# Causal multi-head attention followed by a top-2 mixture-of-experts layer

A Trainium2 kernel in raw Bass, and a series of changes to it. Each change is traced through the code, then its result is given.

In the attention part every engine runs its own `iteration(i, h, even)` through `schedule`, and each pair (i, h) advances groups, a group being one half of the heads of one batch. PE computes the scores of a group twice in three calls, u = 0 to 2: into `s1` for the row maxima and, transposed, into `s2` for the exponentials; both tensors hold two PSUM banks. The vector engine reduces `s1` into `negmax` and builds `qs`, `ks` and `km`, GPSIMD builds `qm`, the scalar engine fills `pk1` and `pk0` from `s2`, and PE weighs the values with them. Counting semaphores such as `s1_ps`, `max_ready`, `s2_ps` and `exp_ready` order the engines, with thresholds computed from the group number g. A second part runs the expert matmuls over rows scattered by expert and mixes the two results of each row.

## The inputs

The reference program's inputs, by name, type and shape:

~~~text
L0_attn_x: float32 [32, 256, 128]
L0_attn_W_Q: float32 [128, 128]
L0_attn_W_K: float32 [128, 128]
L0_attn_W_V: float32 [128, 128]
L0_attn_W_O: float32 [128, 128]
L0_ffn_ln_w: float32 [128]
L0_ffn_Wg: float32 [128, 8]
L0_ffn_bg: float32 [8]
L0_ffn_W1a: float32 [8, 128, 512]
L0_ffn_b1a: float32 [8, 512]
L0_ffn_W1b: float32 [8, 128, 512]
L0_ffn_b1b: float32 [8, 512]
L0_ffn_W2: float32 [8, 512, 128]
L0_ffn_b2: float32 [8, 128]
~~~

## The kernel

This version passes the check below. Parts that the changes do not touch are left out, as marked.

~~~python
import concourse.bass as bass
from concourse import mybir
from contextlib import ExitStack
def build_program(nc, x_in, wq_in, wk_in, wv_in, wo_in, const_f32, const_bf16, ln_w_in, wg_in, bg_in, w1a_in, b1_in,
                  w1b_in, w2_in, b2_in, route_f32, route_bf16, empty_in, result_rows_in, out):
    fp32 = mybir.dt.float32
    fp32r = mybir.dt.float32r
    bf16 = mybir.dt.bfloat16
    i32, u32 = mybir.dt.int32, mybir.dt.uint32
    ALU = mybir.AluOpType
    ACT = mybir.ActivationFunctionType
    AX = mybir.AxisListType
    P = 128
    NB, S, D = x_in.shape
    H, HD = 16, 8
    NT = S // P
    NC, NG = 4, 4
    TILES = NB * NT
    EPS = 1e-5
    RMS_EPS = 2.0 ** -23
    E, _, F = w1a_in.shape
    FC = F // P
    CHUNK = 4 * P
    SLOT_TILES = 2 * TILES * P // CHUNK + E - 1
    REGION = TILES * P // CHUNK + 1
    EMPTY_TILES = SLOT_TILES - 2 * TILES * P // CHUNK
    RT = 2 * NT
    QT = 4
    END_LINKS = 17
    QUADS = TILES // QT
    ROW = D + 4
    QK_SCALE = float(HD) ** -0.5
    ctx = ExitStack()
    with ctx:
        def sb(name, shape, dt):
            return ctx.enter_context(nc.sbuf_tensor(name, shape, dt))
        def sem(name):
            return ctx.enter_context(nc.semaphore(name))
# ... lines 39 to 43 left out
        xs_dram = nc.dram_tensor("expert_inputs", [(E * REGION + EMPTY_TILES) * CHUNK, ROW], fp32, kind="Internal").ap()
        ys_dram = nc.dram_tensor("expert_outputs", [2 * TILES * P + (EMPTY_TILES + E) * CHUNK, D], fp32, kind="Internal").ap()
# ... lines 46 to 61 left out
        def wait(eng, semaphore, value):
            if not isinstance(value, int) or value > 0:
                eng.wait_ge(semaphore, value)
        with ExitStack() as part_a:
            def sba(name, shape, dt):
                return part_a.enter_context(nc.sbuf_tensor(name, shape, dt))
# ... lines 68 to 152 left out
            s1 = part_a.enter_context(nc.psum_tensor("s1", [P, 2, 512], fp32))
            s2 = part_a.enter_context(nc.psum_tensor("s2", [P, 2, 512], fp32))
            X = [part_a.enter_context(nc.psum_tensor(f"x{i}", [P, 512], fp32)) for i in range(4)]
# ... lines 156 to 177 left out
            split_done = sem("split_done")
            s1_ps = sem("s1_ps")
            max_ready = sem("max_ready")
            maxT_ps = sem("maxT_ps")
            max_hi = sem("max_hi")
            maxT_ready = sem("maxT_ready")
            max_placed = [sem(f"max_placed{p}") for p in range(2)]
            s2_ps = sem("s2_ps")
            exp_ready = sem("exp_ready")
            pv_ps = sem("pv_ps")
            oT_ready = sem("oT_ready")
# ... lines 189 to 195 left out
            FIRST, LAST = -2, NB + 4
            STEADY = 6
            HALVES = 2 * NB
            def schedule(eng, iteration):
                def step(i):
                    for h in range(2):
                        iteration(i, h, even=i % 2 == 0)
                for i in range(FIRST, STEADY):
                    step(i)
                with eng.Fori(STEADY, NB - 4, 2) as i:
                    for h in range(2):
                        iteration(i, h, even=True)
                    for h in range(2):
                        iteration(i + 1, h, even=False)
                for i in range(NB - 4, LAST):
                    step(i)
            def within(n):
                return not isinstance(n, int) or 0 <= n < NB
            def cap(value, limit):
                return min(value, limit) if isinstance(value, int) else value
            def as_rows(buffer):
                return buffer[:, 0:RT * 2 * ROW].rearrange("p (t a r) -> p t a r", t=RT, a=2)
            last_rows = (as_rows(pk0[:, :, :, :].rearrange("p c g s -> p (c g s)")),
                         as_rows(pk1[:, :, :, :, :].rearrange("p a c g s -> p (a c g s)")))
            def rows_and_slots(i):
                if isinstance(i, int) and i >= NB:
                    return last_rows[(i - NB) // 2], last_slots[(i - NB) // 2]
                return xrows, slot_now
            def picks_at(i, even):
                return even and (not isinstance(i, int) or 4 <= i < LAST)
            def sends_at(i, even):
                return not even and (not isinstance(i, int) or 5 <= i < LAST)
            def pair_of(i, h):
                return i + 1 + h, 1 - h, 2 * i + 3 + h
            block = part_a.enter_context(nc.Block())
            @block.sync
            def _(sp):
                def load_x(first_batch, batches, loaded):
                    sp.dma_start(xs[:, NT * first_batch:NT * (first_batch + batches), :],
                                 x_in[first_batch:first_batch + batches].rearrange("b (t p) d -> p (b t) d", p=P)
                                 ).then_inc(loaded, 16)
# ... lines 237 to 249 left out
                load_x(2, NB - 2, rest_loaded)
                for ab, src in enumerate((w1a_in, w1b_in)):
                    sp.dma_start(w1[:, :, ab, :], src.rearrange("e p f -> p e f")).then_inc(experts_loaded, 16)
                sp.dma_start(b1[:, :, :], b1_in).then_inc(experts_loaded, 16)
                sp.dma_start(xs_dram[E * REGION * CHUNK:, :], empty_in[E * CHUNK:, :]).then_inc(empty_filled, 16)
                def iteration(i, h, even):
                    n, p = i + h, 1 - h
                    if within(n):
                        g = 2 * i + 1 + h
                        buf = (0 if even else 1) if h == 0 else (1 if even else 0)
                        sp.wait_ge(qm_ready, g + 1)
                        sp.wait_ge(maxT_ready, g + 1)
                        for head in range(NG):
                            row = 32 * head + 28
                            sp.dma_start(qm[buf][row:row + 2, 2 * p:2 * p + 2, head, :].bitcast(fp32),
                                         maxT[2 * head:2 * head + 2, p, :].rearrange("a (c s) -> a c s", c=2).bitcast(fp32)
                                         ).then_inc(max_placed[p], 16)
# ... lines 267 to 273 left out
            def _(pool):
                def zero(buf):
                    return nc.gpsimd.memset(buf.bitcast(fp32), 0.0)
                def inverse_deviation(n):
                    pool.wait_ge(stats_ready, n + 1)
                    pool.sem_inc(turn_p, 1)
                    nc.gpsimd.tensor_scalar(var_eps[:, :], mean_var[:, :, 1], 1.0, EPS, ALU.mult,
                                            ALU.add).then_inc(var_ready, 1)
                    pool.wait_ge(var_ready, n + 1)
                    nc.gpsimd.tensor_tensor(rstd[:, :], var_eps[:, :], minus_half.to_broadcast([P, NT]),
                                            ALU.pow).then_inc(rstd_ready, 1)
                def masked_queries(i, h, even):
                    g = 2 * i + 2 + h
                    buf = 1 if even else 0
                    pool.wait_ge(stack_q, g + 1)
                    wait(pool, s2_ps, 3 * (g - 3))
                    pool.wait_ge(rstd_ready, cap(i + 3, NB))
                    if picks_at(i, even):
                        if h == 0:
                            pool.wait_ge(scale_ready, i - 2)
                            wait(pool, scattered, 64 * (i - 4))
                    if sends_at(i, even) and h == 1:
                        pool.wait_ge(scattered, 64 * (i - 4))
                    pool.sem_inc(turn_p, 1)
                    for head in range(NG):
                        last = nc.gpsimd.tensor_scalar(qm[buf][32 * head:32 * head + 32, 2 * h:2 * h + 2, head, :],
                                                       qs[32 * head:32 * head + 32, 2 * h:2 * h + 2, :].bitcast(fp32), 1.0,
                                                       0.0, ALU.mult, ALU.add)
                    last.then_inc(qm_ready, 1)
                def scale_group(i):
                    links = [0]
                    def link(instruction):
                        links[0] += 1
                        instruction.then_inc(dev_chain, 2)
                        pool.wait_ge(dev_chain, 6 * (i - 4) + 2 * links[0])
                    tt = nc.gpsimd.tensor_tensor
                    half = minus_half.to_broadcast([P, RT])
                    pool.wait_ge(mv_saved, i - 2)
                    wait(pool, xf_ready, i - 4)
                    pool.sem_inc(turn_p, 1)
                    link(nc.gpsimd.tensor_scalar(dev[0][:, :], var_now[:, :], 1.0, EPS, ALU.mult, ALU.add))
                    link(tt(dev[1][:, :], dev[0][:, :], half, ALU.pow))
                    link(tt(dev[2][:, :], dev[1][:, :], dev[1][:, :], ALU.mult))
                    link(tt(dev[3][:, :], dev[2][:, :], var_now[:, :], ALU.mult))
                    pool.sem_inc(turn_p, 1)
                    link(nc.gpsimd.tensor_scalar(dev[4][:, :], dev[3][:, :], 1.0, RMS_EPS, ALU.mult, ALU.add))
                    link(tt(dev[5][:, :], dev[4][:, :], half, ALU.pow))
                    assert links[0] == 6
                    tt(scale[:, :], dev[1][:, :], dev[5][:, :], ALU.mult).then_inc(scale_ready, 2)
                def send_rows(i, h):
                    rows, slots = rows_and_slots(i)
                    pool.wait_ge(slots_ready, i - 3)
                    pool.sem_inc(turn_p, 1)
                    for t in range(2 * h, 2 * h + 2):
                        for choice in range(2):
                            nc.gpsimd.indirect_dma_start(
                                xs_dram, bass.IndirectOffsetOnAxis(slots[:, choice, t:t + 1], 0),
                                rows[:, t, choice, :], None).then_inc(scattered, 16)
                def iteration(i, h, even):
                    if within(i + 1):
                        masked_queries(i, h, even)
                    wait(pool, qm_ready, cap(2 * i + 3 + h, HALVES))
                    if h == 1 and (not isinstance(i, int) or i + 3 < NB):
                        inverse_deviation(i + 3)
# ... lines 338 to 350 left out
                zero(qm[1][:, :, :, :])
                pool.wait_ge(w_loaded, 96)
                inverse_deviation(0)
                nc.gpsimd.memset(va[:, :, :, :, :].rearrange("p a t h e -> p (a t h e)"), 0.0).then_inc(zeroed, 1)
                pool.wait_ge(zeroed, 1)
                nc.gpsimd.memset(va[:, :, :, :, HD:HD + 1], 1.0).then_inc(zeroed, 1)
                schedule(pool, iteration)
            @block.scalar
            def _(act):
                def iteration(i, h, even):
                    par = 0 if even else 1
                    n_p, p_p, g_p = pair_of(i, h)
                    n_m, g_m = i + h, 2 * i + 1 + h
                    if within(n_m):
                        act.wait_ge(maxT_ps, g_m + 1)
                        wait(act, max_placed[1 - h], 64 * n_m)
                        nc.scalar.copy(maxT[:, 1 - h, :], X[2][0:8, :]).then_inc(maxT_ready, 1)
                    if within(n_p):
                        act.wait_ge(proj_k, g_p + 1)
                        wait(act, stack_k, g_p)
                        nc.scalar.copy(hi[:, 0, :, :].rearrange("p c s -> p (c s)"), X[1][:, :]).then_inc(hi_k, 1)
                    n_v, g_v = i - 1 + h, 2 * i - 1 + h
                    if within(n_v):
                        act.wait_ge(pv_ps, 2 * g_v + 2)
                        wait(act, oq_ps, 2 * (i - 2 + h))
                        nc.scalar.copy(oT[:, par if h else 1 - par, 2 * (1 - h):2 * (1 - h) + 2, :].rearrange("p c s -> p (c s)"),
                                       X[0][:, :]).then_inc(oT_ready, 1)
                    g = 2 * i + h
                    if within(i):
                        act.wait_ge(s2_ps, 3 * g + 1)
                        wait(act, pv_ps, 2 * g - 2)
                        nc.scalar.activation(pk1[:, h, :, :, :].rearrange("p c g q -> p c (g q)"), s2[:, :, :],
                                             ACT.Exp).then_inc(exp_ready, 1)
                    if h == 0 and within(i - 2):
                        act.wait_ge(onT_ps, i - 1)
                        nc.scalar.copy(onT[:, :], X[3][:, 0:S]).then_inc(onT_ready, 1)
                    if h == 1 and within(i + 1):
                        act.wait_ge(v_ps, i + 2)
                        nc.scalar.copy(va[:, 1 - par, :, :, 0:HD],
                                       X[3][:, S:2 * S].rearrange("p (t h d) -> p t h d", t=NT, h=H)).then_inc(v_ready, 1)
                    if within(n_p):
                        act.wait_ge(proj_q, g_p + 1)
                        wait(act, stack_q, g_p)
                        nc.scalar.copy(hi[:, 1, :, :].rearrange("p c s -> p (c s)"), X[2][:, :]).then_inc(hi_q, 1)
                    for u in (1, 2):
                        if within(i):
                            act.wait_ge(s2_ps, 3 * g + u + 1)
                            wait(act, pv_ps, 2 * g - 2 + u)
                            nc.scalar.activation(pk0[:, u - 1, :, :].rearrange("p (b h) q -> p b (h q)", b=2), s2[:, :, :],
                                                 ACT.Exp).then_inc(exp_ready, 1)
                    if h == 0 and within(i + 2):
                        act.wait_ge(xnT_ps, i + 3)
                        wait(act, v_ps, i + 1)
                        nc.scalar.copy(xnT[:, par, :], X[3][:, 0:S]).then_inc(xnT_ready, 1)
                    if h == 1 and picks_at(i, even):
                        act.wait_ge(xfT_ps, i - 2)
                        nc.scalar.copy(xfT[:, :], X[3][:, :]).then_inc(xfT_ready, 2)
                schedule(act, iteration)
            @block.vector
            def _(dve):
                tt, ts_, stt = nc.vector.tensor_tensor, nc.vector.tensor_scalar, nc.vector.scalar_tensor_tensor
                reduce = nc.vector.tensor_reduce
                def layer_stats(n):
                    for t in range(NT):
                        nc.vector.bn_stats(stats[:, t, :], xs[:, NT * n + t, :]).then_inc(bn, 1)
                    dve.wait_ge(bn, 2 * n + 2)
                    dve.sem_inc(turn_a, 1)
                    for t in range(NT):
                        last = nc.vector.bn_aggr(mean_var[:, t, :], stats[:, t, :])
                    last.then_inc(stats_ready, 1)
                def normalise(n):
                    dve.wait_ge(rstd_ready, n + 1)
                    wait(dve, xnT_ps, n)
                    for t in range(NT):
                        last = ts_(xn[:, t, :], xs[:, NT * n + t, :], mean_var[:, t, 0:1], rstd[:, t:t + 1], ALU.subtract,
                                   ALU.mult)
                    last.then_inc(xn_ready, 1)
                def stack(q, buf, par, p, g):
                    dve.wait_ge(hi_q if q else hi_k, g + 1)
                    if q:
                        wait(dve, s1_ps, 3 * (g - 1))
                        wait(dve, qm_ready, g - 1)
                    else:
                        wait(dve, s2_ps, 3 * (g - 3))
                    dst = qs[:, 2 * p:2 * p + 2, :] if q else ks[:, par, 2 * p:2 * p + 2, :]
                    stt(dst, hi[:, q, :, :].bitcast(fp32), lo_rows_q if q else lo_rows_k,
                        X[1 + q][:, :].rearrange("p (c s) -> p c s", c=2), ALU.mult, ALU.add).then_inc(stack_q if q else stack_k, 1)
                def masked_keys(par, p, g):
                    dve.wait_ge(stack_k, g + 1)
                    wait(dve, s1_ps, 3 * (g - 1))
                    for head in range(NG):
                        last = nc.vector.tensor_copy(km[32 * head:32 * head + 32, 2 * p:2 * p + 2, head, :],
                                                     ks[32 * head:32 * head + 32, par, 2 * p:2 * p + 2, :])
                    last.then_inc(km_ready, 1)
                def maxima(g, u):
                    dve.wait_ge(s1_ps, 3 * g + u + 1)
                    if u == 0:
                        wait(dve, split_done, g)
                        src = s1[:, :, :].rearrange("p b (g k) -> p (b g) k", k=P)
                        dst = negmax[:, 0, :, :].rearrange("p c g -> p (c g)")
                    else:
                        src = s1[:, :, :].rearrange("p b (g k) -> p (b g) k", k=S)
                        dst = negmax[:, 1, u - 1, :]
                    reduce(dst, src, AX.X, ALU.max, negate=True).then_inc(max_ready, 1)
                def split_maxima(g):
                    dve.wait_ge(max_ready, 3 * g + 3)
                    wait(dve, maxT_ps, g)
                    nc.vector.tensor_copy(parts[:, :, :, :, 0], negmax[:, :, :, :]).then_inc(max_hi, 1)
                    dve.wait_ge(max_hi, g + 1)
                    tt(parts[:, :, :, :, 1], negmax[:, :, :, :], parts[:, :, :, :, 0].bitcast(fp32),
                       ALU.subtract).then_inc(split_done, 1)
                def weighted_values(i, t):
                    dve.wait_ge(oq_ps, 2 * i - 1 + t)
                    wait(dve, onT_ps, i - 1)
                    o = X[1][:, :].rearrange("p (h e) -> p h e", h=H)
                    nc.vector.reciprocal(rden[:, t, :], o[:, :, HD]).then_inc(rden_ready, 1)
                    dve.wait_ge(rden_ready, 2 * i - 1 + t)
                    tt(on[:, t, :, :], o[:, :, 0:HD], rden[:, t, :].unsqueeze(2).to_broadcast([P, H, HD]),
                       ALU.mult).then_inc(on_ready, 1)
                def add_attention(i):
                    dve.wait_ge(y_ps, i - 1)
# ... lines 472 to 484 left out
                def save_statistics(i, even):
                    dve.wait_ge(mv1_ready, i - 1)
                    nc.vector.tensor_copy(mv_all[:, bass.ds(NT * (i - 2), NT), :], mv1[:, :, :])
                    if even:
                        wait(dve, scale_ready, i - 2)
                    start = 0 if even else NT
                    nc.vector.tensor_copy(var_now[:, start:start + NT], mv1[:, :, 1]).then_inc(mv_saved, 1)
                def scaled_rows(i):
# ... lines 493 to 505 left out
                def pick_expert(choice, group2):
                    links = [6 * choice]
                    def link(instruction):
                        links[0] += 1
                        instruction.then_inc(chain_b, 2)
                        dve.wait_ge(chain_b, 12 * group2 + 2 * links[0])
                    def over_e(v):
                        return v.unsqueeze(2).to_broadcast([P, RT, E])
                    pref = preference.unsqueeze(1).to_broadcast([P, RT, E])
                    if choice == 0:
# ... lines 516 to 518 left out
                        dve.wait_ge(lg_taken, group2 + 2)
                    lg = rest if choice else logits
                    link(reduce(first[:, choice, :], lg[:, :, :], AX.X, ALU.max))
                    nc.vector.tensor_copy(best[:, choice, bass.ds(2 * group2, RT)], first[:, choice, :])
                    link(tt(marks[:, :, :], lg[:, :, :], over_e(first[:, choice, :]), ALU.is_equal))
                    link(tt(marks[:, :, :], marks[:, :, :], pref, ALU.mult))
                    link(reduce(foremost[:, choice, :], marks[:, :, :], AX.X, ALU.max))
                    link(tt(top[:, choice, :, :], pref, over_e(foremost[:, choice, :]), ALU.is_equal))
                    if choice == 0:
                        link(stt(rest[:, :, :], top[:, 0, :, :], -3e38, lg[:, :, :], ALU.mult, ALU.add))
                    else:
                        link(tt(chosen[:, :, :], top[:, 0, :, :], top[:, 1, :, :], ALU.add))
                        dve.sem_inc(chosen_ready, 2)
                    assert links[0] == 6 * choice + 6
                def places_of_rows(i):
                    links = [0]
                    def link(instruction):
                        links[0] += 1
                        instruction.then_inc(chain_c, 2)
                        dve.wait_ge(chain_c, 5 * (i - 5) + 2 * links[0])
# ... lines 539 to 544 left out
                    link(tt(places[:, :, :, :], top[:, :, :, :], place[:, :, :].unsqueeze(1).to_broadcast([P, 2, RT, E]), ALU.mult))
                    link(reduce(slot[:, :, :], places[:, :, :, :], AX.X, ALU.add))
                    link(nc.vector.tensor_copy(rows_and_slots(i)[1][:, :, :], slot[:, :, :]))
                    assert links[0] == 5
# ... lines 549 to 558 left out
                def iteration(i, h, even):
                    par = 0 if even else 1
                    n_p, p_p, g_p = pair_of(i, h)
                    par_p = 1 - par if h == 0 else par
                    g = 2 * i + 2 + h
                    if isinstance(i, int) and i == -1 and h == 1:
# ... lines 565 to 598 left out
                def link(instruction):
                    links[0] += 1
                    instruction.then_inc(chain, 1)
                    dve.wait_ge(chain, links[0])
# ... lines 603 to 614 left out
                link(tt(past[:, :, :], numbers, ends[0:1, 3, :].unsqueeze(1).to_broadcast([1, n_, E]), ALU.is_ge))
                link(nc.vector.tensor_reduce(expert_f[:, :], past[:, :, 0:E - 1], AX.X, ALU.add))
                link(nc.vector.tensor_copy(expert[:, :], expert_f[:, :]))
                link(tt(skips[:, :, :], past[:, :, :], skip[0:1, :].unsqueeze(1).to_broadcast([1, n_, E]), ALU.mult))
                link(nc.vector.tensor_reduce(tile_f[:, 0, :], skips[:, :, :], AX.X, ALU.add))
                link(tt(tile_f[:, 1, :], tile_f[:, 0, :], slot_numbers, ALU.add))
                link(nc.vector.tensor_copy(slot_tile[:, :], tile_f[:, 1, :]))
# ... lines 622 to 624 left out
            def _(pe):
                pe.wait_ge(w_loaded, 96)
                pe.wait_ge(wq_scaled, 1)
                pe.wait_ge(wb_scaled, 1)
                def project(q, par, p):
                    w, const = ((wk, const_k), (wq, const_q))[q]
                    for c in range(2):
                        ch = 2 * p + c
                        dst = X[1 + q][:, c * S:(c + 1) * S]
                        nc.tensor.matmul(dst, const[:, ch, :], pos_rows, start=True, stop=False)
                        last = nc.tensor.matmul(dst, w[:, ch, :], xnT[:, par, :], start=False, stop=True)
                    last.then_inc(proj_q if q else proj_k, 1)
                def scores_for_max(g, p, u):
                    if u == 0:
                        pe.wait_ge(km_ready, g + 1)
                        pe.wait_ge(stack_q, g + 1)
                    wait(pe, max_ready, 3 * g + u)
                    for b in range(2):
                        if u == 0:
                            c = 2 * p + b
                            nc.tensor.matmul(s1[:, b, :], qs[:, c, 0:P], km[:, c, :, 0:P], start=True, stop=False)
                            last = nc.tensor.matmul(s1[:, b, :], ident_bf, causal, start=False, stop=True)
                        else:
                            c = 2 * p + u - 1
                            nc.tensor.matmul(s1[:, b, :], qs[:, c, P:S], km[:, c, 2 * b:2 * b + 2, :], start=True, stop=False)
                            diag = s1[:, b, :].rearrange("p (g k) -> p g k", g=2)[:, :, P:S]
                            last = nc.tensor.matmul(diag, ident_bf, causal[:, 0:2 * P], start=False, stop=True)
                    last.then_inc(s1_ps, 1)
                def scores_for_exp(i, g, p, par, u):
                    if u == 0:
                        pe.wait_ge(max_placed[p], 64 * (i + 1))
                    wait(pe, exp_ready, 3 * g + u)
                    for b in range(2):
                        if u == 0:
                            c = 2 * p + b
                            nc.tensor.matmul(s2[:, b, :], ks[:, par, c, P:S], qm[par][:, c, :, P:S], start=True, stop=False)
                            last = nc.tensor.matmul(s2[:, b, :], ident_bf, causalT, start=False, stop=True)
                        else:
                            c = 2 * p + u - 1
                            nc.tensor.matmul(s2[:, b, :], ks[:, par, c, 0:P], qm[par][:, c, 2 * b:2 * b + 2, :],
                                             start=True, stop=False)
                            diag = s2[:, b, :].rearrange("p (g q) -> p g q", g=2)[:, :, 0:P]
                            last = nc.tensor.matmul(diag, ident_bf, causalT[:, 0:2 * P], start=False, stop=True)
                    last.then_inc(s2_ps, 1)
                def weigh_values(g, p, par, c):
                    pe.wait_ge(exp_ready, 3 * g + 2 + c)
                    if c == 0:
                        wait(pe, oT_ready, g)
                    first_head = NG * (2 * p + c)
                    for head in range(NG):
                        nc.tensor.matmul(X[0][32 * head:32 * head + 32, c * S:(c + 1) * S], va[:, par, 0, first_head + head, :],
                                         pk0[:, c, head, :], start=True, stop=False)
                    for head in range(NG):
                        last = nc.tensor.matmul(X[0][32 * head:32 * head + 32, c * S + P:(c + 1) * S],
                                                va[:, par, 1, first_head + head, :], pk1[:, p, c, head, :], start=False, stop=True)
                    last.then_inc(pv_ps, 1)
                def transpose_rows(i):
                    pe.wait_ge(xf_ready, i - 2)
                    for t in range(RT):
                        last = nc.tensor.transpose(X[3][:, t * P:(t + 1) * P], rows_and_slots(i)[0][:, t, 0, 0:D], ident)
                    last.then_inc(xfT_ps, 2)
                def router(i):
                    pe.wait_ge(xfT_ready, i - 2)
                    for t in range(RT):
                        last = nc.tensor.matmul(X[3][:, t * E:(t + 1) * E], xfT[:, t * P:(t + 1) * P], wg[:, :],
                                                start=True, stop=True)
                    last.then_inc(lg_done, 2)
                def count_rows(i):
                    pe.wait_ge(chosen_ready, i - 3)
                    for t in range(RT + 1):
                        for earlier in range(t):
                            last = nc.tensor.matmul(X[3][:, t * E:(t + 1) * E], ones, chosen[:, earlier, :],
                                                    start=earlier == 0, stop=t == RT and earlier == RT - 1)
                        if t < RT:
                            last = nc.tensor.matmul(X[3][:, t * E:(t + 1) * E], before, chosen[:, t, :], start=t == 0, stop=True)
                    last.then_inc(place_ps, 2)
                def iteration(i, h, even):
                    par = 0 if even else 1
                    n_p, p_p, g_p = pair_of(i, h)
                    par_p = 1 - par if h == 0 else par
                    g_e, g_m = 2 * i + h, 2 * i + 2 + h
                    if within(i - 1 + h):
                        weigh_values(g_e - 1, 1 - h, par if h else 1 - par, 1)
                    if within(i + 1):
                        scores_for_max(g_m, h, 0)
# ... lines 710 to 732 left out
                    if h == 1 and within(i + 1):
                        pe.wait_ge(xnT_ready, cap(i + 3, NB))
                        wait(pe, x1_ready, i - 1)
                        for t in range(NT):
                            last = nc.tensor.matmul(X[3][:, S + t * D:S + (t + 1) * D], xnT[:, 1 - par, t * P:(t + 1) * P], wv[:, :],
                                                    start=True, stop=True)
                        last.then_inc(v_ps, 1)
                    if within(i + 1):
# ... lines 741 to 750 left out
                    if h == 0 and within(i - 2):
                        pe.wait_ge(onT_ready, i - 1)
                        for t in range(NT):
                            last = nc.tensor.matmul(X[3][:, S + t * D:S + (t + 1) * D], onT[:, t * P:(t + 1) * P], wo[:, :],
                                                    start=True, stop=True)
                        last.then_inc(y_ps, 1)
                    if h == 1 and picks_at(i, even):
# ... lines 758 to 785 left out
        with ExitStack() as part_b:
            def sbb(name, shape, dt):
                return part_b.enter_context(nc.sbuf_tensor(name, shape, dt))
            def psb(name, shape, dt=fp32):
                return part_b.enter_context(nc.psum_tensor(name, shape, dt))
# ... lines 791 to 831 left out
            def experts(eng, first, n):
                return nc.values_load_multi_w_load_instructions(expert[0:1, bass.ds(first + 1, n)], [eng.engine],
                                                                min_val=0, max_val=E - 1)[1]
            def slot_schedule(eng, iteration, load=True):
                def step(j):
                    e = experts(eng, max(j - 1, -1), 3) if load else None
                    if load and j < 0:
                        e = (None,) + e
                    iteration(j // 2, j % 2, e, nxt=j + 1 < SLOT_TILES, mid=0 <= j < SLOT_TILES, last=j >= 1)
                for j in range(-1, 2):
                    step(j)
                with eng.Fori(1, SLOT_TILES // 2, 1) as k:
                    e = experts(eng, 2 * k - 1, 4) if load else (0,) * 4
                    for s in range(2):
                        iteration(k, s, e[s:s + 3], nxt=True, mid=True, last=True)
# ... lines 847 to 854 left out
                def load(k, s):
                    j = 2 * k + s
                    wait(sp, xgT_ps, j - 1)
                    wait(sp, next_taken, j - 1)
                    tile = nc.values_load_multi_w_load_instructions(slot_tile[0:1, bass.ds(j + 1, 1)], [sp.engine], min_val=0,
                                                                    max_val=E * REGION + EMPTY_TILES - 1)[1][0]
                    rows = xs_dram[bass.ds(tile * CHUNK, CHUNK), :].rearrange("(t p) r -> p t r", p=P)
                    sp.dma_start(xg[:, s, :, :], rows).then_inc(xg_loaded[s], 16)
# ... lines 863 to 872 left out
                def load_results(q, m):
                    for choice in range(2):
                        rows = ys_dram[bass.ds(choice * TILES * P + q * CHUNK, CHUNK), :].rearrange("(t p) d -> p t d", p=P)
                        sp.dma_start(yg[:, m, choice, :, :], rows).then_inc(y_loaded[m], 16)
                def store(q):
                    sp.wait_ge(mixed, q + 1)
                    sp.dma_start(out_rows[:, bass.ds(QT * q, QT), :], xs[:, bass.ds(QT * q, QT), :]).then_inc(out_stored, 16)
# ... lines 880 to 889 left out
            @block_b.gpsimd
            def _(pool):
                def iteration(k, s, e, nxt, mid, last):
                    if last:
                        pool.wait_ge(y_ready, 2 * k + s)
                        pool.sem_inc(turn, 1)
                        for t in range(4):
                            nc.gpsimd.indirect_dma_start(
                                ys_dram, bass.IndirectOffsetOnAxis(result_now[:, 1 - s, t:t + 1], 0),
                                ys[:, 1 - s, t, :], None).then_inc(y_scattered[1 - s], 16)
                slot_schedule(pool, iteration, load=False)
            @block_b.scalar
            def _(act):
                act.wait_ge(exp_wanted, 1)
                nc.scalar.activation(t64[1][:, :], t64[0][:, :], ACT.Exp).then_inc(exp_done, 1)
                act.wait_ge(routed, 1)
                act.wait_ge(experts_loaded, 48)
                def iteration(k, s, e, nxt, mid, last):
                    j = 2 * k + s
                    def weights():
                        nc.scalar.activation(w1_now[:, 1 - s, 0, :, :].rearrange("p a f -> p (a f)"),
                                             w1[:, bass.ds(e[2], 1), :, :].rearrange("p e a f -> p (e a f)"),
                                             ACT.Identity, bias=0.0, scale=ln_w[:, 0:1]).then_inc(w_hi, 1)
                    if not mid and nxt:
                        weights()
                    if mid:
                        act.wait_ge(bias_ready, j + 1)
                    for c in range(FC):
                        if mid:
                            act.wait_ge(ab_done, 8 * j + 2 * c + 1)
                            nc.scalar.activation(sa[:, c % 2, :], ab_ps[c % 2][0][:, :], ACT.Silu,
                                                 bias=bias_now[:, s, c:c + 1]).then_inc(silu_ready, 1)
                        if nxt and c == 0:
                            act.wait_ge(xgT_ps, j + 2)
                            wait(act, ab_done, 8 * j)
                            nc.scalar.copy(xhl[:, 1 - s, 0, :], xt_ps[:, :]).then_inc(xhi_ready, 1)
                        if nxt and mid and c == 1:
                            weights()
                slot_schedule(act, iteration)
                with act.Fori(0, QUADS // 4, 1) as k:
                    for m in range(4):
                        act.wait_ge(y_loaded[m], 32 * (k + 1))
                        for t in range(QT):
                            last = nc.scalar.activation(yg[:, m, 1, t, :], yg[:, m, 1, t, :], ACT.Identity, bias=0.0,
# ... lines 934 to 936 left out
            def _(dve):
                links = [END_LINKS]
                def link(instruction):
                    links[0] += 1
                    instruction.then_inc(chain, 1)
                    dve.wait_ge(chain, links[0])
# ... lines 943 to 950 left out
                def iteration(k, s, e, nxt, mid, last):
                    j, o = 2 * k + s, 1 - s
                    def hidden(c):
                        dve.wait_ge(silu_ready, 4 * j + c + 1)
                        dve.wait_ge(ab_done, 8 * j + 2 * c + 2)
                        stt(hT[:, s, c, :], ab_ps[c % 2][1][:, :], bias_now[:, s, FC + c:FC + c + 1], sa[:, c % 2, :],
                            ALU.add, ALU.mult).then_inc(h_ready, 1)
# ... lines 958 to 960 left out
                    if last:
                        dve.wait_ge(next_taken, j)
                        wait(dve, y_scattered[o], 64 * (k if s else k - 1))
                        nc.vector.tensor_copy(result_now[:, o, :], result_next[:, o, :]).then_inc(next_moved, 1)
                    if nxt:
# ... lines 966 to 988 left out
                def mix(k, m):
                    q = 4 * k + m
                    dve.wait_ge(y_loaded[m], 32 * (k + 1))
                    for t in range(QT):
                        tile = bass.ds(QT * q + t, 1)
                        last = stt(yg[:, m, 0, t, :], yg[:, m, 0, t, :], weight[:, 0, tile],
                                   xs[:, tile, :].rearrange("p a d -> p (a d)"), ALU.mult, ALU.add)
                    last.then_inc(half_mixed, 1)
                    dve.wait_ge(half_mixed, q + 1)
                    dve.wait_ge(second_weighted, q + 1)
                    tt(xs[:, bass.ds(QT * q, QT), :], yg[:, m, 0, :, :], yg[:, m, 1, :, :], ALU.add).then_inc(mixed, 1)
# ... lines 1000 to 1007 left out
                    def hidden(c):
                        wait(pe, h_ready, 4 * j + c - 1)
                        for ab in range(2):
                            for m, (xpart, wpart) in enumerate(((0, 0), (0, 1), (1, 0))):
                                last_i = nc.tensor.matmul(ab_ps[c % 2][ab][:, :], w1_now[:, s, wpart, ab, c * P:(c + 1) * P],
                                                          xhl[:, s, xpart, :], start=m == 0, stop=m == 2)
                            last_i.then_inc(ab_done, 1)
# ... lines 1015 to 1039 left out
def bf16_parts(value, np, bf16):
    high = float(np.float32(value).astype(bf16))
    return high, value - high
def layout_constants():
# ... lines 1044 to 1046 left out
    P, S, NC, NG, H, E, TILES = 128, 256, 4, 4, 16, 8, 64
# ... lines 1048 to 1073 left out
    b16 = np.concatenate([np.eye(P), np.tile(causal, (1, 4)), np.tile(causal.T, (1, 4)), pos,
                          const_q.reshape(P, -1), const_k.reshape(P, -1)], 1).astype(bf16)
    route = np.concatenate([np.tile(E - np.arange(E), (P, 1)), np.tile(17 * 512 * np.arange(E), (P, 1)),
                            np.tile(np.arange(2 * TILES // 4 + E + 2) - 1.0, (P, 1))],
# ... lines 1078 to 1084 left out
def wide(w, np):
    out = np.zeros((128, 4, 4, 32), w.dtype)
    wt = w.T.reshape(128, 4, 4, 8)
    for copy in range(3):
        out[:, :, :, 4 + 8 * copy:12 + 8 * copy] = wt
    return out.reshape(128, 4, 128)
def kernel(L0_attn_x, L0_attn_W_Q, L0_attn_W_K, L0_attn_W_V, L0_attn_W_O, L0_ffn_ln_w, L0_ffn_Wg, L0_ffn_bg, L0_ffn_W1a,
# ... lines 1092 to 1096 left out
    E, F, D = L0_ffn_W2.shape
# ... lines 1098 to 1104 left out
    for n, a in enumerate(ins):
        a = np.ascontiguousarray(a)
        arrays[f"in_{n}_dram"] = a
        args.append(nc.dram_tensor(f"in_{n}_dram", a.shape, mybir.dt.from_np(a.dtype), kind="ExternalInput").ap())
    args.append(nc.dram_tensor("out_0_dram", L0_attn_x.shape, mybir.dt.float32, kind="ExternalOutput").ap())
# ... lines 1110 to 1113 left out
~~~

## The check

Each version is built for the chip and then run in the instruction-level simulator with its race detector on. The run must end, and the outputs must be finite and agree with the reference within bounds. A version can fail by a data race (a PSUM bank conflict among them), a semaphore race, a deadlock, NaN or inf, wrong values, a read of memory that it has not written, or a refusal by the build. The simulator fills memory that was never written with NaN and refuses most reads of bytes that still belong to an earlier tile.

## Change 1, to the kernel above

~~~diff
--- before.py
+++ after.py
@@ -286,7 +286,7 @@
                     g = 2 * i + 2 + h
                     buf = 1 if even else 0
                     pool.wait_ge(stack_q, g + 1)
-                    wait(pool, s2_ps, 3 * (g - 3))
+                    wait(pool, s2_ps, 6 * (g - 3))
                     pool.wait_ge(rstd_ready, cap(i + 3, NB))
                     if picks_at(i, even):
                         if h == 0:
@@ -377,10 +377,11 @@
                                        X[0][:, :]).then_inc(oT_ready, 1)
                     g = 2 * i + h
                     if within(i):
-                        act.wait_ge(s2_ps, 3 * g + 1)
                         wait(act, pv_ps, 2 * g - 2)
-                        nc.scalar.activation(pk1[:, h, :, :, :].rearrange("p c g q -> p c (g q)"), s2[:, :, :],
-                                             ACT.Exp).then_inc(exp_ready, 1)
+                        for b in range(2):
+                            act.wait_ge(s2_ps, 6 * g + b + 1)
+                            nc.scalar.activation(pk1[:, h, b, :, :].rearrange("p g q -> p (g q)"), s2[:, b, :],
+                                                 ACT.Exp).then_inc(exp_ready, 1)
                     if h == 0 and within(i - 2):
                         act.wait_ge(onT_ps, i - 1)
                         nc.scalar.copy(onT[:, :], X[3][:, 0:S]).then_inc(onT_ready, 1)
@@ -394,10 +395,11 @@
                         nc.scalar.copy(hi[:, 1, :, :].rearrange("p c s -> p (c s)"), X[2][:, :]).then_inc(hi_q, 1)
                     for u in (1, 2):
                         if within(i):
-                            act.wait_ge(s2_ps, 3 * g + u + 1)
                             wait(act, pv_ps, 2 * g - 2 + u)
-                            nc.scalar.activation(pk0[:, u - 1, :, :].rearrange("p (b h) q -> p b (h q)", b=2), s2[:, :, :],
-                                                 ACT.Exp).then_inc(exp_ready, 1)
+                            for b in range(2):
+                                act.wait_ge(s2_ps, 6 * g + 2 * u + b + 1)
+                                nc.scalar.activation(pk0[:, u - 1, 2 * b:2 * b + 2, :].rearrange("p h q -> p (h q)"),
+                                                     s2[:, b, :], ACT.Exp).then_inc(exp_ready, 1)
                     if h == 0 and within(i + 2):
                         act.wait_ge(xnT_ps, i + 3)
                         wait(act, v_ps, i + 1)
@@ -437,23 +439,25 @@
                         X[1 + q][:, :].rearrange("p (c s) -> p c s", c=2), ALU.mult, ALU.add).then_inc(stack_q if q else stack_k, 1)
                 def masked_keys(par, p, g):
                     dve.wait_ge(stack_k, g + 1)
-                    wait(dve, s1_ps, 3 * (g - 1))
+                    wait(dve, s1_ps, 6 * (g - 1))
                     for head in range(NG):
                         last = nc.vector.tensor_copy(km[32 * head:32 * head + 32, 2 * p:2 * p + 2, head, :],
                                                      ks[32 * head:32 * head + 32, par, 2 * p:2 * p + 2, :])
                     last.then_inc(km_ready, 1)
                 def maxima(g, u):
-                    dve.wait_ge(s1_ps, 3 * g + u + 1)
                     if u == 0:
                         wait(dve, split_done, g)
-                        src = s1[:, :, :].rearrange("p b (g k) -> p (b g) k", k=P)
-                        dst = negmax[:, 0, :, :].rearrange("p c g -> p (c g)")
-                    else:
-                        src = s1[:, :, :].rearrange("p b (g k) -> p (b g) k", k=S)
-                        dst = negmax[:, 1, u - 1, :]
-                    reduce(dst, src, AX.X, ALU.max, negate=True).then_inc(max_ready, 1)
+                    for b in range(2):
+                        dve.wait_ge(s1_ps, 6 * g + 2 * u + b + 1)
+                        if u == 0:
+                            src = s1[:, b, :].rearrange("p (g k) -> p g k", k=P)
+                            dst = negmax[:, 0, b, :]
+                        else:
+                            src = s1[:, b, :].rearrange("p (g k) -> p g k", k=S)
+                            dst = negmax[:, 1, u - 1, 2 * b:2 * b + 2]
+                        reduce(dst, src, AX.X, ALU.max, negate=True).then_inc(max_ready, 1)
                 def split_maxima(g):
-                    dve.wait_ge(max_ready, 3 * g + 3)
+                    dve.wait_ge(max_ready, 6 * g + 6)
                     wait(dve, maxT_ps, g)
                     nc.vector.tensor_copy(parts[:, :, :, :, 0], negmax[:, :, :, :]).then_inc(max_hi, 1)
                     dve.wait_ge(max_hi, g + 1)
@@ -638,8 +642,8 @@
                     if u == 0:
                         pe.wait_ge(km_ready, g + 1)
                         pe.wait_ge(stack_q, g + 1)
-                    wait(pe, max_ready, 3 * g + u)
                     for b in range(2):
+                        wait(pe, max_ready, 6 * g + 2 * u + b - 1)
                         if u == 0:
                             c = 2 * p + b
                             nc.tensor.matmul(s1[:, b, :], qs[:, c, 0:P], km[:, c, :, 0:P], start=True, stop=False)
@@ -649,12 +653,12 @@
                             nc.tensor.matmul(s1[:, b, :], qs[:, c, P:S], km[:, c, 2 * b:2 * b + 2, :], start=True, stop=False)
                             diag = s1[:, b, :].rearrange("p (g k) -> p g k", g=2)[:, :, P:S]
                             last = nc.tensor.matmul(diag, ident_bf, causal[:, 0:2 * P], start=False, stop=True)
-                    last.then_inc(s1_ps, 1)
+                        last.then_inc(s1_ps, 1)
                 def scores_for_exp(i, g, p, par, u):
                     if u == 0:
                         pe.wait_ge(max_placed[p], 64 * (i + 1))
-                    wait(pe, exp_ready, 3 * g + u)
                     for b in range(2):
+                        wait(pe, exp_ready, 6 * g + 2 * u + b - 1)
                         if u == 0:
                             c = 2 * p + b
                             nc.tensor.matmul(s2[:, b, :], ks[:, par, c, P:S], qm[par][:, c, :, P:S], start=True, stop=False)
@@ -665,9 +669,9 @@
                                              start=True, stop=False)
                             diag = s2[:, b, :].rearrange("p (g q) -> p g q", g=2)[:, :, 0:P]
                             last = nc.tensor.matmul(diag, ident_bf, causalT[:, 0:2 * P], start=False, stop=True)
-                    last.then_inc(s2_ps, 1)
+                        last.then_inc(s2_ps, 1)
                 def weigh_values(g, p, par, c):
-                    pe.wait_ge(exp_ready, 3 * g + 2 + c)
+                    pe.wait_ge(exp_ready, 2 * (3 * g + 2 + c))
                     if c == 0:
                         wait(pe, oT_ready, g)
                     first_head = NG * (2 * p + c)
~~~

The change makes s1_ps, s2_ps, max_ready and exp_ready count single banks, six per group instead of three, and splits the reductions and exponentials to match. Two things are to be checked: whether stack, waiting for 3 * (g - 1) on s1_ps and 3 * (g - 3) on s2_ps, writes qs and ks only after their earlier readers finish, and whether each per-bank wait before a matmul covers that bank's last read.

The q call of `stack` for group g overwrites the half of `qs` used by group g - 2, after waiting for `hi_q` at g + 1. The scalar engine makes that copy in an iteration that opens with `act.wait_ge(maxT_ps, g_m + 1)`, where g_m = g - 2. Those transposed maxima exist only after `split_maxima(g - 2)`, behind six reductions, the last of which awaited `s1_ps` at 6(g - 1). `qm_ready` at g - 1 covers `masked_queries`. For `ks` the old group is g - 4. The copy into `hi_k` follows its exponentials on the scalar engine, whose queue is strict FIFO by the Trainium skill ("PSUM — Partial Sum Buffer"). The last of them awaited `s2_ps` at 6(g - 4) + 6 = 6(g - 3). Both writes are ordered, although the factor three alone is too small.

Bank b at step u was last read at step u - 1, or at step 2 of group g - 1. Counted from one, that read is number 6g + 2u + b - 1, exactly the awaited `max_ready` or `exp_ready`. `weigh_values` awaits 6g + 4 and 6g + 6, which are whole steps.

Verdict: it passes the check.

Result: the version passed the check.

## Change 2, on top of change 1

~~~diff
--- before.py
+++ after.py
@@ -430,10 +430,10 @@
                 def stack(q, buf, par, p, g):
                     dve.wait_ge(hi_q if q else hi_k, g + 1)
                     if q:
-                        wait(dve, s1_ps, 3 * (g - 1))
+                        wait(dve, s1_ps, 6 * (g - 1))
                         wait(dve, qm_ready, g - 1)
                     else:
-                        wait(dve, s2_ps, 3 * (g - 3))
+                        wait(dve, s2_ps, 6 * (g - 3))
                     dst = qs[:, 2 * p:2 * p + 2, :] if q else ks[:, par, 2 * p:2 * p + 2, :]
                     stt(dst, hi[:, q, :, :].bitcast(fp32), lo_rows_q if q else lo_rows_k,
                         X[1 + q][:, :].rearrange("p (c s) -> p c s", c=2), ALU.mult, ALU.add).then_inc(stack_q if q else stack_k, 1)
~~~

The change doubles the two thresholds in stack, to 6 * (g - 1) on s1_ps and 6 * (g - 3) on s2_ps. Two things are to be checked: whether PE can reach both counts without first needing the stack_q or stack_k increment that the waiting call makes, and whether those counts mean that the matmuls reading the old halves of qs and ks have finished.

The count 6(g - 1) on `s1_ps` is six banks for each of groups 0 to g - 2, and the last of these needs `stack_q` only at g - 1. The call first waits for `hi_q` at g + 1. That copy follows the scalar engine's wait for `maxT_ps` at g - 1, the maxima of group g - 2, whose last reduction awaited `s1_ps` at 6(g - 2) + 6. The k call first waits for `hi_k`, copied after the exponentials of group g - 4, whose last wait was `s2_ps` at 6(g - 4) + 6. Each new threshold is therefore already met when the vector engine arrives, and no new cycle arises.

`qs` is indexed by p, the parity of g, so its old half belongs to group g - 2; `ks` is indexed by `par` and p, so its old half belongs to group g - 4. Every bank's last matmul carries the increment. The Trainium skill ("PSUM — Partial Sum Buffer") states that matmuls complete in program order and that such an increment fires on completion. So 6(g - 1) and 6(g - 3) close exactly those groups, and `qm_ready` at g - 1 covers the other reader of `qs`.

Verdict: it passes the check.

Result: the version passed the check.

## Change 3, on top of change 1

~~~diff
--- before.py
+++ after.py
@@ -439,7 +439,7 @@
                         X[1 + q][:, :].rearrange("p (c s) -> p c s", c=2), ALU.mult, ALU.add).then_inc(stack_q if q else stack_k, 1)
                 def masked_keys(par, p, g):
                     dve.wait_ge(stack_k, g + 1)
-                    wait(dve, s1_ps, 6 * (g - 1))
+                    wait(dve, s1_ps, 3 * (g - 1))
                     for head in range(NG):
                         last = nc.vector.tensor_copy(km[32 * head:32 * head + 32, 2 * p:2 * p + 2, head, :],
                                                      ks[32 * head:32 * head + 32, par, 2 * p:2 * p + 2, :])
~~~

The change sets the wait of masked_keys on s1_ps to 3 * (g - 1), where s1_ps rises by six per group. Two things are to be checked: whether every matmul of scores_for_max reading the old half of km finishes before masked_keys rewrites it, and whether stack, whose thresholds also use a factor of three, writes qs and ks only after their earlier readers finish.

`masked_keys` for group g writes the half of `km` that the matmuls of `scores_for_max` read for group g - 2; these end at 6(g - 1) on `s1_ps`. Its first line waits for `stack_k` at g + 1, and that increment belongs to a `stack` call behind `hi_k` at g + 1. The scalar engine copies `hi_k` for g after `act.wait_ge(maxT_ps, g_m + 1)` in the same iteration, with g_m = g - 2. The transposed maxima of g - 2 need `split_maxima(g - 2)`, which awaits six reductions of that group, the last behind `s1_ps` at 6(g - 2) + 6. So the old matmuls are over, whatever the weaker threshold says.

`stack` writes `qs` behind `hi_q` at g + 1, copied later in that same scalar iteration, so the matmuls of g - 2 have ended there too; `qm_ready` at g - 1 covers `masked_queries`. `ks` alternates by `par` and p, so its old reader on PE is `scores_for_exp` of g - 4. Before the `hi_k` copy for g, the scalar engine had waited for `s2_ps` at 6(g - 4) + 4 + 1 + 1 = 6(g - 3), which ends that group.

Verdict: it passes the check.

Result: the version passed the check.

## Change 4, on top of change 2

~~~diff
--- before.py
+++ after.py
@@ -657,8 +657,8 @@
                 def scores_for_exp(i, g, p, par, u):
                     if u == 0:
                         pe.wait_ge(max_placed[p], 64 * (i + 1))
+                    wait(pe, exp_ready, 3 * g + u)
                     for b in range(2):
-                        wait(pe, exp_ready, 6 * g + 2 * u + b - 1)
                         if u == 0:
                             c = 2 * p + b
                             nc.tensor.matmul(s2[:, b, :], ks[:, par, c, P:S], qm[par][:, c, :, P:S], start=True, stop=False)
@@ -669,9 +669,9 @@
                                              start=True, stop=False)
                             diag = s2[:, b, :].rearrange("p (g q) -> p g q", g=2)[:, :, 0:P]
                             last = nc.tensor.matmul(diag, ident_bf, causalT[:, 0:2 * P], start=False, stop=True)
-                        last.then_inc(s2_ps, 1)
+                    last.then_inc(s2_ps, 1)
                 def weigh_values(g, p, par, c):
-                    pe.wait_ge(exp_ready, 2 * (3 * g + 2 + c))
+                    pe.wait_ge(exp_ready, 3 * g + 2 + c)
                     if c == 0:
                         wait(pe, oT_ready, g)
                     first_head = NG * (2 * p + c)
~~~

The change returns scores_for_exp to one exp_ready wait and one s2_ps increment per call, and weigh_values to its threshold of 3 * g + 2 + c. Two things are to be checked: whether the exp_ready thresholds on PE mean that the activations reading s2 and writing pk0 and pk1 have finished, and whether s2_ps reaches the counts that the scalar engine, masked_queries and stack await.

The scalar engine still adds one to `exp_ready` per bank: for group 0, counts 1 and 2 come from u = 0 and write `pk1`, counts 3 and 4 write `pk0[:, 0]`, and counts 5 and 6 write `pk0[:, 1]`. `weigh_values` for group 0 at c = 0 now awaits 3 * 0 + 2 + 0 = 2, met when only `pk1` is written. Its first loop reads `pk0[:, c, head, :]` for all four heads.

Heads 2 and 3 come from activation 4, which awaits `s2_ps` at 4. With one increment per call, group 0 supplies 3, and the fourth belongs to group 1. PE reaches that group (g_e = 1) in an iteration that opens with `weigh_values(g_e - 1, 1 - h, par if h else 1 - par, 1)`, group 0's second half. The first half, c = 0, therefore reads those heads of `pk0` before any activation has written them.

The s2_ps counts awaited by the scalar engine, `masked_queries` and `stack` are also twice what PE supplies. Also, the call at u = 1 needs `exp_ready` only at 1, so it overwrites bank 1 unread. Those faults show in later waits or final values; the unwritten read happens in group 0.

Verdict: it reads memory that it has not written, or goes out of bounds.

Result: the version read memory that it had not written, or went out of bounds.

~~~text
RuntimeError: Attempt to read data for sbuf tensor pk0 (id: 38) accessed memory that's uninitialized
~~~

## Change 5, on top of change 2

~~~diff
--- before.py
+++ after.py
@@ -286,7 +286,7 @@
                     g = 2 * i + 2 + h
                     buf = 1 if even else 0
                     pool.wait_ge(stack_q, g + 1)
-                    wait(pool, s2_ps, 6 * (g - 3))
+                    wait(pool, s2_ps, 3 * (g - 3))
                     pool.wait_ge(rstd_ready, cap(i + 3, NB))
                     if picks_at(i, even):
                         if h == 0:
~~~

The change sets the wait of masked_queries on s2_ps to 3 * (g - 3), where s2_ps rises by six per group. Two things are to be checked: whether every scores_for_exp matmul reading the old half of qm[buf] finishes before masked_queries rewrites it, and whether the stack_q increment that masked_queries awaits comes after stack's own wait for 6 * (g - 3) on s2_ps.

`masked_queries` for group g = 2 * i + 2 + h writes `qm[buf]`, chosen by batch parity, in the half chosen by h. The previous user is group g - 4, whose `scores_for_exp` matmuls end at 6(g - 4) + 6 = 6(g - 3) on `s2_ps`. The first wait is `pool.wait_ge(stack_q, g + 1)`, and the `stack` call making that increment waits for `hi_q` at g + 1. The scalar engine makes this copy one iteration after the exponentials of group g - 4, because an iteration that copies `hi_q` for g computes exponentials for g - 3. Their last bank awaited `6 * g + 2 * u + b + 1` with u = 2 and b = 1, which for g - 4 is 6(g - 3). The old matmuls have therefore finished before GPSIMD writes.

In `stack` the wait for 6 * (g - 3) on `s2_ps` stands in the `else` branch, taken by the call that increments `stack_k`. The q branch awaits `s1_ps` and `qm_ready`, so that wait is not in the q call itself. It does not need to be, since in the q call the `hi_q` wait precedes that branch and carries the same count through the scalar engine.

Verdict: it passes the check.

Result: the version passed the check.
